# A change to a kernel

A Trainium2 kernel in Tile. Each change is traced through the code before it is run; then its result is given, and at the end why.

## The inputs

From the reference program:

~~~python
kernel_name = 'mk_adj_resnorm_d2_adj_256_068f74'
~~~

The reference program's inputs, by name, type and shape:

~~~text
x: float32 [2708, 256]
adj: float32 [2708, 2708]
L0_gnn_W1: float32 [64, 256]
L0_gnn_W2: float32 [64, 64]
L0_gnn_W3: float32 [64, 256]
L0_gnn_U1: float32 [2, 256, 256]
L0_gnn_U2: float32 [2, 256, 256]
L0_gnn_ln_g: float32 [256]
L0_gnn_ln_b: float32 [256]
L1_gnn_W: float32 [4, 256, 64]
L1_gnn_a: float32 [4, 128, 1]
~~~

## The kernel

This version passes the check below. Parts that the changes do not touch are left out, as marked.

~~~python
from contextlib import ExitStack
import concourse.bass as bass
import concourse.tile as tile
from concourse import mybir
from concourse.masks import make_identity
from concourse._compat import with_exitstack
F32 = mybir.dt.float32
BF16 = mybir.dt.bfloat16
I32 = mybir.dt.int32
AF = mybir.ActivationFunctionType
ALU = mybir.AluOpType
AX = mybir.AxisListType
PSUM = bass.MemoryType.PSUM
P = 128
TOP_P = 0.9
LN_EPS = 1e-5
NEG_SLOPE = 0.2
CHUNK = 512
CHUNKS_0, SORTED_0 = 16, 56
CHUNKS_1, SORTED_1 = 28, 48
SEGS = 7
GUESS = (-15.51493, 1.904322, -0.01908268)
STEP = (0.8376, 6.606, 0.9177, 3.68, 3.28)
JUMP = (0.665, 13.0, 0.2)
NARROW = 26.0
SPEND_BETWEEN, SPEND_1 = 14, (12, 11, 11, 12, 11, 11)
HELD, WAITING = 6, 4
SIDE = 32
LN2 = 0.6931471805599453
Z_LOW, Z_HIGH = 1e-25, 1e30
# ... lines 31 to 47 left out
):
    nc = tc.nc
    N, D = x.shape
    DA = w1T.shape[1]
    STEPS = u1T.shape[0]
    H, _, FO = gat_w.shape
    DC = D // P
    NT = (N + P - 1) // P
    rows = [P] * 16 + [110] * 6
    assert sum(rows) == N and len(rows) == NT
    off = [sum(rows[:t]) for t in range(NT + 1)]
    chunks = [(c, min(CHUNK, N - c)) for c in range(0, N, CHUNK)]
    HT = NT // 2
# ... lines 61 to 67 left out
    const = ctx.enter_context(tc.tile_pool(name="const", bufs=1))
    small = ctx.enter_context(tc.tile_pool(name="small", bufs=4))
    def by_tile(dst, src, nt0=0, nt1=NT):
        t = nt0
        while t < nt1:
            u = t
            while u < nt1 and rows[u] == rows[t]:
                u += 1
            nc.sync.dma_start(
                dst[: rows[t], t - nt0 : u - nt0, :],
                src[off[t] : off[u]].rearrange("(t p) d -> p t d", p=rows[t]),
            )
            t = u
    HALF, PAIRS = D // 2, NT // 2
    xe = const.tile([P, NT, D + 2], F32, name="xe")
    for one in (HALF, D + 1):
        nc.gpsimd.memset(xe[:, :, one : one + 1], 1.0)
    wx = const.tile([P, DC, D + 2 * H], F32, name="wx")
    ident = const.tile([P, P], F32, name="ident")
    make_identity(nc, ident)
    minus_half = const.tile([P, 1], F32, name="minus_half")
    nc.gpsimd.memset(minus_half, -0.5)
    sb, tj, s_src = (const.tile([P, NT, H], F32, name=k) for k in ("sb", "tj", "s_src"))
    kept = ctx.enter_context(tc.tile_pool(name="kept", bufs=1, space=bass.MemoryType.DRAM))
    vd = [kept.tile([P, D], F32, name=f"v_{t}") for t in range(NT)]
    xd = kept.tile([P, NT, D], F32, name="xd")
    bad = const.tile([1, 1], I32, name="bad")
    g_sb = const.tile([P, D], F32, name="g_sb")
    b_sb = const.tile([P, D], F32, name="b_sb")
    LATE = 3
    x_late = const.tile([P, LATE, D], F32, name="x_late")
    engines = {nc.tensor.engine, nc.scalar.engine, nc.vector.engine, nc.gpsimd.engine}
    def load_x(dst):
        step = 4
        for t0 in range(0, NT, step):
            by_tile(dst[:, t0:, 0:D], x, t0, min(t0 + step, NT))
    def layernorm(dst, src, m):
        st = small.tile([P, 6], F32, name="ln_st")
        nc.vector.bn_stats(st[:m], src)
        mv = small.tile([P, 2], F32, name="ln_mv")
        nc.vector.bn_aggr(mv[:m], st[:m])
        ve = small.tile([P, 1], F32, name="ln_ve")
        nc.vector.tensor_scalar(ve[:m], mv[:m, 1:2], LN_EPS, None, op0=ALU.add)
        rs = small.tile([P, 1], F32, name="ln_rs")
# ... lines 112 to 116 left out
    def layernorm_beside(dst, src, m):
        col = {k: small.tile([P, 1], F32, name=f"lb_{k}")[:m] for k in ("nm", "sq", "rs", "nb")}
        nm, sq, rs, nb = col.values()
        nc.scalar.activation(dst, src, AF.Copy, accum_out=sq)
        nc.gpsimd.tensor_scalar(nm, sq, -1.0 / D, None, op0=ALU.mult)
        yield
        nc.scalar.activation(dst, src, AF.Square, bias=nm, accum_out=sq)
        nc.gpsimd.tensor_scalar(sq, sq, 1.0 / D, LN_EPS, op0=ALU.mult, op1=ALU.add)
        nc.gpsimd.tensor_tensor(rs, sq, minus_half[:m], op=ALU.pow)
        nc.gpsimd.tensor_mul(nb, nm, rs)
        yield
        nc.scalar.activation(dst, src, AF.Identity, scale=rs, bias=nb)
    def sources(t, pool, room, queue=nc.sync, src=None):
# ... lines 130 to 134 left out
        xT = pool.tile([P, DC, P], F32, name="xT")
# ... lines 136 to 146 left out
        vt = pool.tile([P, D], F32, name="cs")
# ... lines 148 to 153 left out
    def norms(t, hh, xt):
        m = rows[t]
        yield from layernorm(hh, hh, m)
        nc.gpsimd.tensor_mul(hh, hh, g_sb[:m])
        nc.gpsimd.tensor_add(hh, hh, xt[:m])
        yield
        yield from layernorm(hh, hh, m)
        yield
        yield
    GT = 8
    spans = [list(range(g, min(g + GT, NT))) for g in range(0, NT, GT)]
    GW = GT * rows[0]
    assert all(rows[t] == rows[span[0]] for span in spans for t in span)
    shared = [
        kept.tile([len(span) * H, rows[span[0]]], F32, name=f"shared{g}")
        for g, span in enumerate(spans)
    ]
    line = const.tile([GT * H, P], F32, name="line")
    def share(g, tr):
        span, m = spans[g], rows[spans[g][0]]
        k = len(span) * H
        nc.tensor.transpose(
            tr[:k, 0, :m],
            s_src[:m, span[0] : span[-1] + 1, :].rearrange("p t h -> p (t h)"), ident[:m, :m],
        )
        nc.scalar.activation(line[:k, :m], tr[:k, 0, :m], AF.Exp, scale=1.0 - NEG_SLOPE)
        nc.sync.dma_start(shared[g], line[:k, :m])
    def spread(g, r):
        lines = shared[g].rearrange("(t h) m -> h t m", h=H)
        n = len(spans[g]) * rows[spans[g][0]]
        for k in range(2):
            for h in range(2):
                nc.sync.dma_start(
                    r[k][:, h, :n].rearrange("p (t m) -> p t m", t=len(spans[g])),
                    lines[2 * k + h].partition_broadcast(P),
                )
    first = list(range(GT, NT - LATE)) + list(range(GT)) + list(range(NT - LATE, NT))
    def neighbours(g, j, adjp):
        k = rows[j]
        i0, i1 = off[spans[g][0]], off[spans[g][-1] + 1]
        bar = adjp.tile([P, NT - HT, P], F32, name="blk")
        bar = bar.rearrange("p t d -> p (t d)")[:k, : i1 - i0]
        nc.sync.dma_start(bar, adjT[off[j] : off[j + 1], i0:i1])
        nc.scalar.activation(bar, bar, AF.Sign)
        nc.scalar.activation(bar, bar, AF.Square)
        if j in spans[g]:
            own = bar[:, off[j] - i0 : off[j + 1] - i0]
            nc.vector.tensor_tensor(own, own, ident[:k, :k], op=ALU.max)
        return bar
    def room(pool):
        return [
            pool.tile([P, N], F32, name="e")[:, : 2 * GW].rearrange("p (h i) -> p h i", h=2)
            for _ in range(2)
        ]
    def turned(e, m, n, pool, ps, copy):
        grp = groups[n]
        tr = ps.tile([P, 4, P], F32, name="tr")
        for q, t in enumerate(grp):
            nc.tensor.transpose(
                tr[: rows[t], q, :m], e[:m, off[t] : off[t + 1]], ident[:m, :m]
            )
        eT = pool.tile([P, 4, P], F32, name="eT")
        k = rows[grp[0]]
        copy(eT[:k, : len(grp), :m], tr[:k, : len(grp), :m])
        return eT
    def weigh(acc, ahead, m, value, turn_next, between=None):
        for n, grp in enumerate(groups):
            eT, ahead = ahead, turn_next(n + 1)
            for q, t in enumerate(grp):
                nc.tensor.matmul(
                    acc, eT[: rows[t], q, :m], value(t),
                    start=(t == 0), stop=(t == NT - 1),
                )
            if between:
                between(n)
        return ahead
    def general_layer0():
        with ExitStack() as l0:
            rowp = l0.enter_context(tc.tile_pool(name="rowp", bufs=2))
            w0 = l0.enter_context(tc.tile_pool(name="w0", bufs=1))
            w1_sb = w0.tile([P, DC, DA], F32, name="w1_sb")
            w3_sb = w0.tile([P, DC, DA], F32, name="w3_sb")
            w2_sb = w0.tile([P, DA], F32, name="w2_sb")
            u_sb = w0.tile([P, STEPS, 2, DC, D], F32, name="u_sb")
# ... lines 238 to 246 left out
            NB = 24
            halves = w0.tile([P, NB], F32, name="halves")
            for k in range(NB):
                nc.gpsimd.memset(halves[:, k : k + 1], 2.0 ** (-k))
            keep = l0.enter_context(tc.tile_pool(name="keep", bufs=1))
            ep = l0.enter_context(tc.tile_pool(name="ep", bufs=2))
            wk = l0.enter_context(tc.tile_pool(name="wk", bufs=1))
            tpp = l0.enter_context(tc.tile_pool(name="tpp", bufs=4))
            adjp = l0.enter_context(tc.tile_pool(name="adjp", bufs=2))
            ps_lg = l0.enter_context(tc.tile_pool(name="ps_lg", bufs=2, space=PSUM))
            ps_tr = l0.enter_context(tc.tile_pool(name="ps_tr", bufs=2, space=PSUM))
            ps_ac = l0.enter_context(tc.tile_pool(name="ps_ac", bufs=2, space=PSUM))
            ps_sm = l0.enter_context(tc.tile_pool(name="ps_sm", bufs=2, space=PSUM))
            qT = keep.tile([P, N], F32, name="qT")
            kT = keep.tile([P, N], F32, name="kT")
            xf1 = keep.tile([P, NT, D], F32, name="xf1")
            xa1 = keep.tile([P, NT, D], F32, name="xa1")
            rinv = keep.tile([P, NT], F32, name="rinv")
            def project(s, t, src):
                m = rows[t]
                lo, hi = s * DA, (s + 1) * DA
                tp = ps_sm.tile([P, DC, P], F32, name="sm")
                for c in range(DC):
                    nc.tensor.transpose(tp[:, c, :m], src[:m, c * P : (c + 1) * P], ident[:m, :m])
                xT = rowp.tile([P, DC, P], F32, name="xT")
                nc.scalar.copy(xT[:, :, :m], tp[:, :, :m])
                pj = ps_sm.tile([P, 3, P], F32, name="sm")
# ... lines 274 to 279 left out
                h1 = rowp.tile([P, P], F32, name="h1")
                nc.scalar.copy(h1[lo:hi, :m], pj[lo:hi, 0, :m])
                nc.scalar.copy(kT[lo:hi, off[t] : off[t + 1]], pj[lo:hi, 1, :m])
                nc.tensor.matmul(
                    pj[lo:hi, 2, :m], w2_sb[lo:hi, :], h1[lo:hi, :m], start=True, stop=True
                )
                nc.scalar.copy(qT[lo:hi, off[t] : off[t + 1]], pj[lo:hi, 2, :m])
            def scores(s, t):
                m = rows[t]
                lo, hi = s * DA, (s + 1) * DA
                e = ep.tile([P, N], F32, name="e")
                for c0, w in chunks:
                    lg = ps_lg.tile([P, CHUNK], F32, name="lg")
                    nc.tensor.matmul(
                        lg[:m, :w], qT[lo:hi, off[t] : off[t + 1]], kT[lo:hi, c0 : c0 + w],
                        start=True, stop=True,
                    )
                    nc.scalar.copy(e[:m, c0 : c0 + w], lg[:m, :w])
                nmx = small.tile([P, 1], F32, name="nmx")
                nc.vector.tensor_reduce(nmx[:m], e[:m], axis=AX.X, op=ALU.max, negate=True)
                z = small.tile([P, 1], F32, name="z")
                nc.scalar.activation(e[:m], e[:m], AF.Exp, bias=nmx[:m], accum_out=z[:m])
                tau = small.tile([P, 1], F32, name="tau")
                nc.vector.tensor_scalar(tau[:m], z[:m], TOP_P, None, op0=ALU.mult)
                return e, tau
            def top_p(t, e, tau):
                m = rows[t]
                cand = small.tile([P, 1], F32, name="cand")
                mass = small.tile([P, 1], F32, name="mass")
                hit = small.tile([P, 1], F32, name="hit")
                nc.vector.memset(cand, 2.0 ** (-15 + 8))
                def evaluate():
                    scr = wk.tile([P, N], F32, name="scr")
                    nc.vector.scalar_tensor_tensor(
                        scr[:m], e[:m], cand[:m], e[:m],
                        op0=ALU.is_ge, op1=ALU.mult, accum_out=mass[:m],
                    )
# ... lines 317 to 327 left out
                bits = small.tile([P, NB], F32, name="bits")
# ... lines 329 to 346 left out
                same = wk.tile([P, N], BF16, name="same")
                n_same = small.tile([P, 1], F32, name="n_same")
# ... lines 349 to 352 left out
                ntheta = small.tile([P, 1], F32, name="ntheta")
                nc.vector.tensor_scalar(ntheta[:m], theta[:m], -1.0, None, op0=ALU.mult)
                rth = small.tile([P, 1], F32, name="rth")
                nc.vector.reciprocal(rth[:m], theta[:m])
                above = small.tile([P, 1], F32, name="above")
# ... lines 358 to 360 left out
                need = small.tile([P, 1], F32, name="need")
# ... lines 362 to 364 left out
                count = wk.tile([P, N], F32, name="scr")
# ... lines 366 to 375 left out
                rden = small.tile([P, 1], F32, name="rden")
                nc.vector.reciprocal(rden[:m], mass[:m])
                return rden
            def attend(t, e, rden, cur, dst):
                m = rows[t]
                ac = ps_ac.tile([P, CHUNK], F32, name="ac")
                def turn_next(n):
                    return turned(e, m, n, tpp, ps_tr, nc.scalar.copy) if n < len(groups) else None
                weigh(ac[:m, :D], turn_next(0), m, lambda j: cur[: rows[j], j, 0:D], turn_next)
                nc.scalar.activation(dst, ac[:m, :D], AF.Copy, scale=rden[:m])
            def walk(s, t, dst):
                m = rows[t]
                blk = adjp.tile([P, NT, P], F32, name="blk")
                by_tile(blk[:, :, :m], adjT[:, off[t] : off[t + 1]])
                cur, w = (xe, D + 1) if s == 0 else (xf1, D)
                ac = ps_ac.tile([P, CHUNK], F32, name="ac")
# ... lines 392 to 397 left out
                if s == 0:
                    rsum = small.tile([P, 1], F32, name="rsum")
                    nc.vector.tensor_scalar(rsum[:m], ac[:m, D : D + 1], 1.0, None, op0=ALU.add)
                    nc.vector.reciprocal(r, rsum[:m])
                own = rowp.tile([P, D], F32, name="own")
                nc.vector.tensor_add(own[:m], ac[:m, :D], cur[:m, t, 0:D])
                nc.vector.tensor_scalar(dst, own[:m], r, None, op0=ALU.mult)
            def finish(t, xf2, xa2):
                m = rows[t]
                terms = (xf1[:m, t, :], xa1[:m, t, :], xf2[:m], xa2[:m])
                yT = rowp.tile([P, STEPS * 2 * DC, P], F32, name="yT")
                for n in range(STEPS):
                    tp = ps_sm.tile([P, 2 * DC, P], F32, name="sm")
# ... lines 411 to 417 left out
                zp = ps_ac.tile([P, CHUNK], F32, name="ac")
# ... lines 419 to 425 left out
                hh = rowp.tile([P, D], F32, name="hh")
# ... lines 427 to 434 left out
            for s in range(STEPS):
                cur = xe if s == 0 else xa1
                ahead = scores(s, 0)
                for t in range(NT):
# ... lines 439 to 444 left out
                    else:
                        xf = rowp.tile([P, D], F32, name="xf2")
                        xa = rowp.tile([P, D], F32, name="xa2")
# ... lines 448 to 454 left out
            for t in range(NT):
                for _ in sources(t, rowp, lambda: ps_tr.tile([P, 4, P], F32, name="tr")):
                    pass
    def fast_layer0(ep, adjp):
        l0 = ExitStack()
        heldp, finp, rowp, tpp, w0, keep, sortp, keepb, wk = (
            l0.enter_context(tc.tile_pool(name=name, bufs=bufs))
            for name, bufs in (
                ("heldp", HELD), ("finp", 2), ("rowp", 2), ("tpp", 3), ("w0", 1),
                ("keep", 1), ("sortp", 1), ("keepb", 1), ("wk", 1),
            )
        )
        BW = PAIRS * P
        ps_lg, ps_wk, ps_at, ps_tr = (
            l0.enter_context(tc.tile_pool(name=name, bufs=bufs, space=PSUM))
            for name, bufs in (("ps_lg", 2), ("ps_wk", 1), ("ps_at", 1), ("ps_tr", 1))
        )
        HN = N // 2
# ... lines 473 to 476 left out
        u_sb = w0.tile([P, 2, DC, STEPS, D], F32, name="u_sb")
        wkqk = w0.tile([P, DC, 3, DA], F32, name="wkqk")
        tmp = heldp.tile([P, D], F32, name="xa1")
        w1_raw = tmp[:, 0:P].rearrange("p (c e) -> p c e", c=DC)
        w2_sb = tmp[:DA, P : P + DA]
        w1_sb = heldp.tile([P, D], F32, name="xa1")[:DA].rearrange("p (c d) -> p c d", c=DC)
# ... lines 483 to 486 left out
        xm = keep.tile([P, NT, D], F32, name="xm")
        load_x(xm)
        for s in range(STEPS):
            for k, u in enumerate((u1T, u2T)):
                nc.sync.dma_start(u_sb[:, k, :, s], u[s].rearrange("(c p) e -> p c e", p=P))
        nc.sync.dma_start(g_sb, ln_g.partition_broadcast(P))
        nc.sync.dma_start(b_sb, ln_b.partition_broadcast(P))
        def constant(name, value, width=1, pool=w0):
            c = pool.tile([P, width], F32, name=name)
            nc.gpsimd.memset(c, value)
            return c
# ... lines 498 to 502 left out
        place = w0.tile([P, 8], F32, name="place")
# ... lines 504 to 512 left out
        wants = const.tile([P, NT, SEGS], F32, name="wants")
        haves = const.tile([P, NT, SEGS], F32, name="haves")
        nc.gpsimd.memset(wants, 0.0)
        nc.gpsimd.memset(haves, 0.0)
        ba = keepb.tile([P, NT, D], F32, name="ba")
        qT = keep.tile([P, N], F32, name="qT")
        dram = l0.enter_context(tc.tile_pool(name="dram", bufs=1, space=bass.MemoryType.DRAM))
        c1 = [dram.tile([P, D], F32, name=f"c1_{t}") for t in range(NT)]
        c2 = [dram.tile([P, D], F32, name=f"c2_{t}") for t in range(NT)]
        c3 = {t: dram.tile([P, D], F32, name=f"c3_{t}") for t in range(NT - WAITING)}
        kT = [wk.tile([P, HN], F32, name="junk"), keep.tile([P, HN], F32, name="kT1")]
        rinv = keep.tile([P, NT], F32, name="rinv")
        BLOCKS = ("D11", "S2", "S3", "S1", "D22", "S4")
        mixed = {
            (key, i): dram.tile([P, PAIRS * rows[2 * i]], F32, name=f"{key}_{i}")
            for key in BLOCKS for i in range(PAIRS)
        }
        xmd = dram.tile([P, NT, D], F32, name="xmd")
# ... lines 531 to 537 left out
        def free_bank():
            if walking:
                return ps_lg.tile([P, 2, CHUNK], F32, name="lg")[:, 0].rearrange(
                    "p (a b) -> p a b", a=4
                )
            turns_taken[0] ^= 1
            return ps_wk.tile([P, CHUNK], F32, name=f"walk{turns_taken[0]}").rearrange(
                "p (a b) -> p a b", a=4
            )
        J_PARTS = ((0, 8, P), (8, PAIRS, 110))
        def compact(flat, m):
            return flat[:, : PAIRS * m].rearrange("p (j d) -> p j d", d=m)
        def new_block(m):
            blk = adjp.tile([P, NT - HT, P], F32, name="blk")
            return compact(blk.rearrange("p t d -> p (t d)"), m)
        def fetch(dst, t, odd):
            cols = adjT[:, off[t] : off[t + 1]]
            for j0, j1, k in J_PARTS:
                src = cols[off[2 * j0] : off[2 * j1]].rearrange(
                    "(j two p) d -> two p j d", two=2, p=k
                )
                nc.sync.dma_start(dst[:k, j0:j1, :], src[odd])
        def put(key, i, src):
            to = compact(mixed[key, i], rows[2 * i])
            for j0, j1, k in J_PARTS:
                nc.sync.dma_start(to[:k, j0:j1, :], src[:k, j0:j1, :])
        def get(key, i, dst):
            at = compact(mixed[key, i], rows[2 * i])
            for j0, j1, k in J_PARTS:
                nc.sync.dma_start(dst[:k, j0:j1, :], at[:k, j0:j1, :])
        def mixes():
            pieces_ = ((0, 4, P), (4, 8, P), (8, PAIRS, 110))
            def load(i):
                m = rows[2 * i]
                b11, b21, b22 = (new_block(m) for _ in range(3))
                both = wk.tile([P, 2 * BW], F32, name="scr")
                b12, n = compact(both[:, :BW], m), compact(both[:, BW:], m)
                if i == 0:
                    for b in (b11, b21, b22, b12):
                        nc.gpsimd.memset(b[:, :, 0:1], 0.0)
                for b, t, odd in (
                    (b11, 2 * i, 0), (b21, 2 * i + 1, 0), (b22, 2 * i + 1, 1), (b12, 2 * i, 1)
                ):
                    fetch(b, t, odd)
                return b11, b12, b21, b22, n
# ... lines 583 to 608 left out
        def query_weights():
            tr = free_bank()
            for c in range(DC):
                nc.tensor.transpose(tr[:DA, c, :], w1_raw[:, c, :], ident)
            nc.vector.tensor_copy(w1_sb, tr[:DA, 0:DC, :])
            for c in range(DC):
                tr = free_bank()
                nc.tensor.matmul(
                    tr[:, 0, :DA], w1_sb[:, c, :], w2_sb, start=True, stop=True
                )
                nc.vector.tensor_copy(wkqk[:, c, 1], tr[:, 0, :DA])
# ... lines 620 to 633 left out
        def turn(src, m, tp, copy, xT=None):
            if xT is None:
                xT = rowp.tile([P, DC, P], F32, name="xT")
            for c in range(DC):
                nc.tensor.transpose(
                    tp[:, c, :m], src[:m, c * P : (c + 1) * P], ident[:m, :m]
                )
            copy(xT[:, :, :m], tp[:, 0:DC, :m])
            return xT
        def scores(s, t):
            m = rows[t]
            cols = slice(off[t], off[t + 1])
            e = ep.tile([P, N], F32, name="e")
            halves = e.rearrange("p (h n) -> p h n", h=2)
            zp = small.tile([P, 3], F32, name="zp")
            for n, (c0, w) in enumerate(pieces):
                lg = ps_lg.tile([P, 2, CHUNK], F32, name="lg")
# ... lines 651 to 668 left out
        def new(name, m):
            return small.tile([P, 1], F32, name=name)[:m]
        def tally(t, e, rth, func, name):
            m = rows[t]
            acc = new(name, m)
            junk = wk.tile([P, HN], F32, name="junk").bitcast(BF16)
            nc.scalar.activation(
                junk[:m], e[:m], func, scale=rth, bias=minus1[:m], accum_out=acc
            )
            return acc
# ... lines 679 to 700 left out
            nc.gpsimd.tensor_mul(g, g, pos)
            nc.gpsimd.tensor_scalar(g, g, 1.0 + STEP[0], STEP[3], op0=ALU.add, op1=ALU.min)
            nc.gpsimd.tensor_scalar(g, g, STEP[2], None, op0=ALU.max)
            nc.gpsimd.tensor_tensor(g, g, power[:m], op=ALU.pow)
            nc.gpsimd.tensor_mul(rth1, rth, g)
            sign = tally(t, e, rth1, AF.Sign, "sign")
            yield
            over = tally(t, e, rth1, AF.Relu, "over")
            yield
            return rth1, sign, over
        def bound(t, e, z, tau, rth, sign, over):
            m = rows[t]
            inv, kept, g, hi, huge = (new(k, m) for k in ("inv", "kept", "g", "hi", "huge"))
            nc.vector.tensor_scalar(
                inv, sign, 0.5, N / 2 + 0.5, op0=ALU.mult, op1=ALU.add
            )
            nc.vector.reciprocal(inv, inv)
            nc.vector.scalar_tensor_tensor(
                kept, tau, rth, over, op0=ALU.mult, op1=ALU.subtract
            )
            nc.vector.tensor_scalar(g, kept, -JUMP[0], JUMP[1], op0=ALU.mult, op1=ALU.add)
            nc.vector.tensor_scalar(g, g, inv, 1.0 + JUMP[0], op0=ALU.mult, op1=ALU.add)
            nc.vector.tensor_scalar(g, g, JUMP[2], None, op0=ALU.max)
            nc.vector.reciprocal(hi, rth)
            nc.vector.scalar_tensor_tensor(hi, hi, g, g, op0=ALU.mult, op1=ALU.mult)
            nc.vector.tensor_scalar(huge, kept, NARROW, 1e38, op0=ALU.is_lt, op1=ALU.mult)
            nc.vector.tensor_add(hi, hi, huge)
            low, rest = new("low", m), new("rest", m)
            scr = wk.tile([P, N], F32, name="scr")
            nc.vector.scalar_tensor_tensor(
                scr[:m], e[:m], hi, e[:m], op0=ALU.is_lt, op1=ALU.mult, accum_out=low
            )
            nc.vector.tensor_sub(rest, low, z)
            nc.vector.tensor_add(rest, rest, tau)
            return scr, rest
        def candidates(s, t, src):
            m = rows[t]
            size = -(-N // parts[s])
            cand = sortp.tile([P, CHUNKS_1, 8], F32, name="cand")[:m, : parts[s]]
            for n in range(parts[s]):
                if n == parts[s] // 2:
                    yield
                nc.vector.max(cand[:, n, :], src[:m, n * size : min(N, (n + 1) * size)])
            return cand
        def settle(s, t, e, cand, tau):
            m = rows[t]
            want = sorted_[s]
            _, nxt, most, above, left = (f[:m, t : t + 1] for f in facts[s])
            nc.vector.tensor_reduce(most, cand[:, :, 7], axis=AX.X, op=ALU.max)
            flat = cand.rearrange("p n k -> p (n k)")
            work = sortp.tile([P, CHUNKS_1 * 8], F32, name="work")[:m, : parts[s] * 8]
            top = sortp.tile([P, SORTED_0], F32, name="top")[:m, :want]
            for k in range(0, want, 8):
                nc.vector.max(top[:, k : k + 8], work if k else flat)
                if k + 8 < want:
                    nc.vector.match_replace(work, top[:, k : k + 8], work if k else flat, 0.0)
            sums = sortp.tile([P, SORTED_0], F32, name="sums")[:m, :want]
            nc.vector.tensor_tensor_scan(sums, top, top, 0.0, op0=ALU.add, op1=ALU.max)
            nc.vector.scalar_tensor_tensor(
                sums, sums, tau, top, op0=ALU.subtract, op1=ALU.is_ge, accum_out=left
            )
            nc.vector.tensor_tensor_reduce(
                sums, sums, top, 1.0, 0.0, op0=ALU.mult, op1=ALU.max, accum_out=nxt
            )
            nc.vector.tensor_scalar(
                sums, top, nxt, None, op0=ALU.is_gt, op1=ALU.add, accum_out=above
            )
            key = e
            if s:
                yield
                need = new("need", m)
                upto = small.tile([P, SEGS], F32, name="upto")[:m]
                nc.vector.tensor_add(need, above, left)
                nc.vector.tensor_scalar(
                    need, need, -1.0, float(want), op0=ALU.mult, op1=ALU.add
                )
                nc.vector.tensor_scalar(work, flat, nxt, None, op0=ALU.is_equal)
                nc.vector.tensor_reduce(
                    haves[:m, t], work.rearrange("p (s k) -> p s k", s=SEGS),
                    axis=AX.X, op=ALU.add,
                )
                nc.vector.tensor_tensor_scan(
                    upto, haves[:m, t], haves[:m, t], 0.0, op0=ALU.add, op1=ALU.max
                )
                nc.vector.tensor_sub(upto, haves[:m, t], upto)
                nc.vector.tensor_scalar(wants[:m, t], upto, need, None, op0=ALU.add)
                few = sortp.tile([P, SEGS, 8], F32, name="few")[:m]
                none = sortp.tile([P, SEGS, 8], F32, name="none")[:m]
                nc.vector.tensor_tensor(
                    few, place[:m].unsqueeze(1).to_broadcast([m, SEGS, 8]),
                    wants[:m, t].unsqueeze(2).to_broadcast([m, SEGS, 8]), op=ALU.is_lt,
                )
                nc.vector.tensor_scalar(none, few, -1.0, None, op0=ALU.add)
                nc.vector.scalar_tensor_tensor(
                    few, few, nxt, none, op0=ALU.mult, op1=ALU.add
                )
                yield
                key = wk.tile([P, N], F32, name="scr")
                for k in range(SEGS):
                    cut = slice(k * seg, min(N, (k + 1) * seg))
                    nc.vector.match_replace(key[:m, cut], few[:, k, :], e[:m, cut], 3e38)
            yield
            den, rden = new("den", m), new("rden", m)
            nc.vector.scalar_tensor_tensor(
                e[:m], key[:m], nxt, e[:m], op0=ALU.is_gt, op1=ALU.mult, accum_out=den
            )
            nc.vector.reciprocal(rden, den)
            return rden
        def search(s, t):
            e, z, tau = yield from scores(s, t)
            if s:
                seen = yield from survey(t, e, z, tau)
                src, rest = bound(t, e, z, tau, *seen)
            else:
                src, rest = e, tau
            yield
            cand = yield from candidates(s, t, src)
            yield
            ready[t] = e, (yield from settle(s, t, e, cand, rest))
        def halves_of(t, m):
            return xe[:m, t, :].rearrange("p (h c) -> p h c", h=2)[:, :, 0:HALF]
        second = slice(HALF + 1, D + 1)
        flat = xm.rearrange("p t d -> p (t d)")
        t3 = flat[:, : PAIRS * HALF].rearrange("p (j c) -> p j c", c=HALF)
        t2, t4 = (
            flat[:, k * PAIRS * HALF : (k + 1) * PAIRS * HALF].rearrange("p (j c) -> p j c", c=HALF)
            for k in (1, 2)
        )
        fourth = flat[:, 3 * PAIRS * HALF :]
        def operand(odd, cols, j0, j1):
            return xe[:, 2 * j0 : 2 * j1, :].rearrange("p (j two) c -> p j two c", two=2)[
                :, :, odd, cols
            ]
        def blend(name, j0, j1, k):
            b11, b12 = operand(0, slice(0, HALF), j0, j1)[:k], operand(0, second, j0, j1)[:k]
            b21, b22 = operand(1, slice(0, HALF), j0, j1)[:k], operand(1, second, j0, j1)[:k]
            u3, u2, u4 = t3[:k, j0:j1], t2[:k, j0:j1], t4[:k, j0:j1]
            if name == "T3":
                nc.vector.tensor_sub(u3, b22, b12)
            elif name == "T2":
                nc.vector.tensor_add(u2, u3, b11)
            elif name == "T1":
                nc.gpsimd.tensor_sub(b12, b12, b11)
            else:
                nc.gpsimd.tensor_sub(u4, b21, u2)
        MOVING = {
            "B11": lambda j, k, w: xe[:k, 2 * j, 0:w],
            "B21": lambda j, k, w: xe[:k, 2 * j + 1, 0:w],
            "B22": lambda j, k, w: xe[:k, 2 * j + 1, second],
            "T1": lambda j, k, w: xe[:k, 2 * j, HALF + 1 : HALF + 1 + w],
            "T2": lambda j, k, w: t2[:k, j, :],
            "T3": lambda j, k, w: t3[:k, j, :],
            "T4": lambda j, k, w: t4[:k, j, :],
        }
        PHASES = (
            ("D11", "B11", 0, True), ("S2", "T2", 1, True), ("A12", "B21", 0, False),
            ("S3", "T3", 1, False), ("S1", "T1", 0, True), ("D22", "T4", 1, True),
            ("S4", "B22", 0, False),
        )
        def walks():
            queue = [(s, i, n) for s in range(STEPS) for i in range(PAIRS) for n in range(7)]
            def load(s, i, n):
                if (s * PAIRS * 7 + i * 7 + n) % 4 == 3:
                    blk = compact(fourth, rows[2 * i])
                else:
                    blk = new_block(rows[2 * i])
                key = PHASES[n][0]
                if key == "A12":
                    fetch(blk, 2 * i, 1)
                else:
                    get(key, i, blk)
                return blk
            def beside(s, t):
                m = rows[t]
                if s and t >= NT - LATE:
                    ca = x_late[:, t - NT + LATE, :]
                    nc.gpsimd.memset(ca[:, 0:1], 0.0)
                else:
                    ca = finp.tile([P, D], F32, name="ca", bufs=4)
                if not s:
                    nc.sync.dma_start(ca[:m], c1[t][:m])
                    return ca, None
                cb = finp.tile([P, D], F32, name="cb")
                nc.sync.dma_start(ca[:m], x[off[t] : off[t + 1], :])
                nc.sync.dma_start(cb[:m], c2[t][:m])
                if t in c3:
                    assert t in stored
                    held[t] = finp.tile([P, D], F32, name="cc")
                    nc.sync.dma_start(held[t][:m], c3[t][:m])
                return ca, cb
            AHEAD = 3
            blocks = [load(*queue[at]) for at in range(AHEAD)]
            walking.append(True)
            yield
            for at, (s, i, n) in enumerate(queue):
                a, b = 2 * i, 2 * i + 1
                m = rows[a]
                _, name, bank, start = PHASES[n]
                while s and (owing & {(t, 0) for t in (NT - 2, NT - 1)} or (n and blending)):
                    yield True
                blk = blocks.pop(0)
                if at + AHEAD < len(queue):
                    blocks.append(load(*queue[at + AHEAD]))
                if n == 0:
                    use = {}
                    xa, xb = (rowp.tile([P, D], F32, name="xw", bufs=4) for _ in range(2))
                if start:
                    use[bank] = ps_wk.tile([P, CHUNK], F32, name=f"walk{(bank + i) % 2}")
                if n == (3 if s else 0):
                    aside = {t: beside(s, t) for t in (a, b)}
                w = HALF + 1 if s == 0 and n in (0, 2, 4) else HALF
                ac = use[bank][:m, :w]
                for j in range(PAIRS):
                    k = rows[2 * j]
                    nc.tensor.matmul(
                        ac, blk[:k, j, :], MOVING[name](j, k, w),
                        start=start and j == 0, stop=j == PAIRS - 1, skip_group_check=True,
                    )
                    if j == PAIRS - 1:
                        left = ac[:, :HALF]
                        if n == 0:
                            nc.scalar.copy(p1[:m], left)
                        elif n == 1:
                            nc.vector.tensor_add(y1[:m], left, p1[:m])
                        elif n == 2:
                            nc.scalar.copy(xa[:m, :HALF], left)
                        elif n == 3:
                            nc.vector.tensor_add(y2[:m], left, p1[:m])
                        elif n == 4:
                            nc.vector.tensor_add(xb[:m, HALF:], left, y2[:m])
                        elif n == 5:
                            nc.vector.tensor_add(xb[:m, :HALF], left, y2[:m])
                        else:
                            nc.vector.tensor_add(xa[:m, HALF:], left, y1[:m])
                        if s == 0 and n in (2, 4):
                            t = a if n == 2 else b
                            nc.vector.reciprocal(rinv[:m, t : t + 1], ac[:, HALF : HALF + 1])
                        if (s, i) == (0, PAIRS - 1):
                            if n in (2, 4, 6):
                                return_rows(n)
                            for t, xw, h in {
                                2: ((a, xa, 0),), 5: ((b, xb, 0),), 6: ((b, xb, 1), (a, xa, 1))
                            }.get(n, ()):
                                owing.add((t, h))
                                doing.append(last_rows(t, xw[:m], aside[t][0], h))
                                next(doing[-1])
                            if n == 6:
                                blending.append(True)
                                doing.append(reblend())
                        else:
                            for t, xw, last in ((b, xb, 5), (a, xa, 6)):
                                if n == last:
                                    doing.append((after_walk0, finish)[s](t, xw[:m], *aside[t]))
                                    next(doing[-1])
                    yield
            walked.append(True)
        def return_rows(n):
            assert len(rows_kept) == NT - 2
            odd, cols = {2: (None, slice(0, HALF)), 4: (0, second), 6: (1, second)}[n]
            src = slice(0, HALF) if n == 2 else slice(HALF, D)
            for t0, t1, k in ((0, 16, P), (16, NT - 2, 110)):
                dst, rows_ = xe[:k, t0:t1, cols], xmd[:k, t0:t1, src]
                if odd is not None:
                    dst, rows_ = (
                        v.rearrange("p (j two) c -> p j two c", two=2)[:, :, odd]
                        for v in (dst, rows_)
                    )
                nc.sync.dma_start(dst, rows_)
        def reblend():
            for name in ("T3", "T2"):
                blend(name, *J_PARTS[0])
            while owing:
                yield
            for name in ("T3", "T2"):
                blend(name, *J_PARTS[1])
            for name in ("T1", "T4"):
                for part in J_PARTS:
                    blend(name, *part)
            blending.clear()
        def after_walk0(t, xw, ca, _):
            m = rows[t]
            yield
            nc.gpsimd.tensor_scalar(xw, xw, rinv[:m, t : t + 1], None, op0=ALU.mult)
            nc.gpsimd.tensor_add(xw, xw, ca[:m])
            nc.gpsimd.dma_start(xmd[:m, t], xw)
            rows_kept.append(t)
        def last_rows(t, xw, ca, h):
            m, cols = rows[t], slice(h * HALF, (h + 1) * HALF)
            yield
            nc.gpsimd.tensor_scalar(
                xw[:, cols], xw[:, cols], rinv[:m, t : t + 1], None, op0=ALU.mult
            )
            nc.gpsimd.tensor_add(halves_of(t, m)[:, h, :], xw[:, cols], ca[:m, cols])
            owing.remove((t, h))
        pair = []
        def after_attention0(t, xa):
            m = rows[t]
            yield
            if t % 2 == 0:
                pair[:] = [rowp.tile([P, DC, 2 * P], F32, name="xT2", bufs=1)]
            both = pair[0]
            xT = both[:, :, m * (t % 2) : m * (t % 2 + 1)]
            tp = free_bank()
            turn(xa, m, tp, nc.scalar.copy, xT)
            yield
            if t % 2:
                pj = free_bank().rearrange("p a b -> p (a b)")
                project(1, off[t - 1], 2 * m, pj, both, nc.scalar.copy, nc.scalar.copy)
                yield
            terms2(t, xT)
        def terms1(t, xT):
            m = rows[t]
            cy = free_bank().rearrange("p a b -> p (a b)")
            for c in range(DC):
                nc.tensor.matmul(
                    cy[:m], xT[:, c, :], u_sb[:, 0, c].rearrange("p s e -> p (s e)"),
                    start=(c == 0), stop=(c == DC - 1),
                )
            cs = rowp.tile([P, D], F32, name="cs")
            nc.scalar.copy(cs[:m], cy[:m, 0:D])
            nc.scalar.copy(
                halves_of(t, m), cy[:m, D : 2 * D].rearrange("p (h c) -> p h c", h=2)
            )
            nc.gpsimd.dma_start(c1[t][:m], cs[:m])
        def terms2(t, xT):
            m = rows[t]
            cy = free_bank().rearrange("p a b -> p (a b)")
            for c in range(DC):
                nc.tensor.matmul(
                    cy[:m], xT[:, c, :m], u_sb[:, 1, c].rearrange("p s e -> p (s e)"),
                    start=(c == 0), stop=(c == DC - 1),
                )
            cs = rowp.tile([P, D], F32, name="cs")
            nc.scalar.copy(cs[:m], cy[:m, 0:D])
            nc.scalar.copy(ba[:m, t, :], cy[:m, D : 2 * D])
            nc.gpsimd.dma_start(c2[t][:m], cs[:m])
        def finish(t, xw, ca, cb):
            m = rows[t]
            yield
            nc.scalar.activation(xw, xw, AF.Copy, scale=rinv[:m, t : t + 1])
            while t not in held or (t >= NT - LATE and not walked):
                yield
            late = t >= NT - LATE
            xt = xe[:m, t, 0:D] if late else lines[t % len(lines)][:m]
            nc.gpsimd.tensor_add(xt, ca[:m], cb[:m])
            nc.gpsimd.tensor_add(xt, xt, xw)
            nc.gpsimd.tensor_add(xt, xt, held.pop(t)[:m])
            nc.gpsimd.tensor_add(ca[:m], ca[:m], b_sb[:m])
            if not late:
                yield
                yield from norms(t, xt, ca)
                yield from sources(t, rowp, free_bank, src=xt)
                nc.sync.dma_start(xd[:m, t], xt)
        going, doing, stored, owing = [], [], set(), set()
        early, walked, blending, begun, rows_kept = [], [], [], [], []
        ready, held = {}, {}
        stream, mixing = walks(), mixes()
        owed = [0]
        def advance(parts):
            for g in list(parts):
                if next(g, parts) is parts:
                    parts.remove(g)
        def slot(spend, begin=None):
            advance(going)
            if begin and begin[1] < NT:
                going.append(search(*begin))
                next(going[-1])
            advance(doing)
            if begun:
# ... lines 1070 to 1075 left out
        def step(s, cur, spend):
            turned_first = None
            for t in range(NT):
                m = rows[t]
                e, rden = ready[t]
                ac = ps_at.tile([P, CHUNK], F32, name="att")
# ... lines 1082 to 1088 left out
                def between(n):
                    last = n == len(groups) - 1
                    if last:
                        xa = heldp.tile([P, D], F32, name="xa1")
                        nc.scalar.activation(xa[:m], ac[:m, :D], AF.Copy, scale=rden)
                        if s and t in c3:
                            nc.gpsimd.dma_start(c3[t][:m], xa[:m])
                            stored.add(t)
                        elif s:
                            held[t] = xa
                        else:
                            doing.append(after_attention0(t, xa))
# ... lines 1101 to 1110 left out
                def turn_next(n):
                    u = t + n // len(groups)
                    if u == NT:
                        return None
                    return turned(ready[u][0], rows[u], n % len(groups), tpp, ps_tr, nc.scalar.copy)
# ... lines 1116 to 1120 left out
        def layer1_weights():
            tmp = wk.tile([P, N], F32, name="scr")
# ... lines 1123 to 1125 left out
            for c in range(DC):
                nc.sync.dma_start(
                    wg[:, c], gat_w[:, c * P : (c + 1) * P, :].rearrange("h p o -> p h o")
                )
            nc.sync.dma_start(
                ga.rearrange("p h o -> p (h o)"),
                gat_a.rearrange("h o u -> (h o u)").partition_broadcast(P),
# ... lines 1133 to 1144 left out
        def turn_x(grp):
            k = rows[grp[0]]
            w, c0 = k * len(grp), off[grp[0]]
            tp = ps_lg.tile([P, 2, CHUNK], F32, name="lg")
            for c in range(DC):
# ... lines 1150 to 1157 left out
        with tc.manual_schedule(engines=engines):
# ... lines 1159 to 1170 left out
            for n in range(10):
                slot(0, (0, n // 4) if n in (0, 4, 9) else None)
                for t in range(n * NT // 10, (n + 1) * NT // 10):
                    terms1(t, x_turned[:, :, off[t] : off[t + 1]])
            layer1_weights()
            begun.append(True)
# ... lines 1177 to 1188 left out
        def verdict(room):
            good = small.tile([P, 2, NT], F32, name="good")
            for s, r in enumerate(sorted_):
                z, nxt, most, above, left = facts[s]
                ok, more = good[:, s, :], small.tile([P, NT], F32, name="more")
# ... lines 1194 to 1228 left out
            total = small.tile([P, 1], F32, name="total")
# ... lines 1230 to 1241 left out
    def layer1(ep, adjp, r=None, verdict=None, early=()):
        l1 = ExitStack()
        DEEP = 3
        pp, rp, *pj, keep, keep_first = (
            l1.enter_context(tc.tile_pool(name=name, bufs=bufs))
# ... lines 1247 to 1251 left out
        ps_u = l1.enter_context(tc.tile_pool(name="ps_u", bufs=2, space=PSUM))
        ps_v = [
            [
                l1.enter_context(tc.tile_pool(name=f"ps_v{k}{c}", bufs=1, space=PSUM))
# ... lines 1256 to 1259 left out
        def bank(k, c):
            return ps_v[k][c].tile([P, CHUNK], F32, name=f"acc{k}_{c}")
        v = {}
        for t in reversed(first):
            v[t] = (keep_first if t in first[:4] else keep).tile([P, H, FO], F32, name=f"v{t}")
        def aux():
            return ps_u.tile([P, H, P], F32, name="aux")
        def settle(g, t, val, den, u, last):
            m = rows[t]
            cols = slice(off[t] - off[spans[g][0]], off[t + 1] - off[spans[g][0]])
            for q in range(2):
                nc.tensor.transpose(u[:m, q, :], val[:, q, cols], ident)
            nc.tensor.transpose(u[:m, 2, :], den[:, cols], ident)
            rden = small.tile([P, H], F32, name="rden")
# ... lines 1274 to 1276 left out
            res = pp.tile([P, H, FO], F32, name="res", bufs=5)
# ... lines 1278 to 1291 left out
            o = pp.tile([P, D], F32, name="o")[:m]
            if last:
                st = small.tile([P, 6], F32, name="ln_st")[:m]
                mv = small.tile([P, 2], F32, name="ln_mv")[:m]
                ve, rs, nb = (small.tile([P, 1], F32, name=f"ln_{k}")[:m] for k in ("ve", "rs", "nb"))
# ... lines 1297 to 1302 left out
                nc.scalar.activation(o, flat, AF.Identity, scale=rs, bias=nb)
                nc.sync.dma_start(out[off[t] : off[t + 1], :], o)
                return
            yield from layernorm_beside(o, flat, m)
            yield
            nc.scalar.dma_start(out[off[t] : off[t + 1], :], o)
        fast = r is not None
        if r is None:
# ... lines 1311 to 1318 left out
        for span in spans:
            gw = off[span[-1] + 1] - off[span[0]]
            cuts.append([(c, min(CHUNK, gw - c)) for c in range(0, gw, CHUNK)])
        targets, masks, probs, acc = {0: r}, {}, {}, {}
        def mask(n):
            if n < len(order):
                g, _, j = order[n]
                if g == 0:
                    (nc.sync if n < DEEP else nc.scalar).dma_start(
                        v[j][: rows[j]].rearrange("p h o -> p (h o)"), vd[j][: rows[j]]
                    )
                masks[n] = early[n] if n < len(early) else neighbours(g, j, adjp)
        def weights(n):
            if n < len(order):
                g, _, j = order[n]
                k, gw = rows[j], off[spans[g][-1] + 1] - off[spans[g][0]]
                probs[n] = [pj[n % DEEP].tile([P, GW], F32, name=f"pt{h}") for h in range(H)]
                bar = masks.pop(n)
                for h, pt in enumerate(probs[n]):
                    nc.vector.scalar_tensor_tensor(
                        pt[:k, :gw], targets[g][h // 2][:k, h % 2, :gw], tj[:k, j, h : h + 1],
                        bar, op0=ALU.max, op1=ALU.mult,
                    )
        def values(n, heads):
            g, at, j = order[n]
            k, at = rows[j], dict(start=(at == 0), stop=(at == NT - 1), skip_group_check=True)
            for c, (c0, w) in enumerate(cuts[g]):
                for h in heads:
                    for o in range(0, FO, SIDE):
                        to = h % 2 * FO + o
                        nc.tensor.matmul(
                            acc[h // 2][c][to : to + SIDE, :w],
                            v[j][:k, h, o : o + SIDE], probs[n][h][:k, c0 : c0 + w], **at,
                        )
        def denominators(n):
            g, at, j = order[n]
            k, at = rows[j], dict(start=(at == 0), stop=(at == NT - 1), skip_group_check=True)
            for c, (c0, w) in enumerate(cuts[g]):
                for h in range(H):
                    nc.tensor.matmul(
                        acc[2][c][h * SIDE : (h + 1) * SIDE, :w],
                        sb[:k, j, h : h + 1].to_broadcast([k, SIDE]),
                        probs[n][h][:k, c0 : c0 + w], **at,
                    )
            del probs[n]
        def prepared(t):
# ... lines 1365 to 1367 left out
            h2 = pp.tile([P, D], F32, name="h2", bufs=LATE)[:m]
            for src, dst in ((hh, h2), (h2, hh)):
# ... lines 1370 to 1372 left out
                st = small.tile([P, 6], F32, name="ln_st")[:m]
                mv = small.tile([P, 2], F32, name="ln_mv")[:m]
                ve, rs, nb = (small.tile([P, 1], F32, name=f"ln_{k}")[:m] for k in ("ve", "rs", "nb"))
# ... lines 1376 to 1392 left out
        def beside(g, i):
# ... lines 1394 to 1401 left out
            if fast and (g, i) == (0, 12):
                nc.gpsimd.memset(xe[:, 0 : NT - LATE, 0:1], 0.0)
                for t0, t1 in ((0, 16), (16, NT - LATE)):
                    nc.sync.dma_start(
                        xe[: rows[t0], t0:t1, 0:D], xd[: rows[t0], t0:t1, :]
                    )
# ... lines 1408 to 1410 left out
            if i == NT // 2 and g + 1 < len(spans):
# ... lines 1412 to 1414 left out
                else:
                    targets[g + 1] = [rp.tile([P, 2, GW], F32, name=f"r{q}") for q in range(2)]
# ... lines 1417 to 1421 left out
        for n in range(0, len(order), 2):
# ... lines 1423 to 1432 left out
            if last:
                val = pp.tile([P, 2, GW], F32, name="val", bufs=1)
                den = pp.tile([P, GW], F32, name="den", bufs=1)
# ... lines 1436 to 1464 left out
    with ExitStack() as both:
        adjp = both.enter_context(tc.tile_pool(name="adjp", bufs=3))
        ep = both.enter_context(tc.tile_pool(name="ep", bufs=3))
# ... lines 1468 to 1471 left out
    with tc.If(flag > 0):
        general_layer0()
        with ExitStack() as again:
            adjp = again.enter_context(tc.tile_pool(name="adjp", bufs=3))
            ep = again.enter_context(tc.tile_pool(name="ep", bufs=3))
            layer1(ep, adjp)
_ARGS = [
# ... lines 1479 to 1491 left out
_OUT = ((2708, 256), "float32")
def kernel(**inputs):
# ... lines 1494 to 1500 left out
    for name, source, order in _ARGS:
# ... lines 1502 to 1504 left out
        args.append(
            nc.dram_tensor(
# ... lines 1507 to 1511 left out
    args.append(nc.dram_tensor("out_0_dram", shape, dt, kind="ExternalOutput").ap())
# ... lines 1513 to 1517 left out
~~~

## The check

Each version is built for the chip and then run in the instruction-level simulator with its race detector on. The run must end, and the outputs must be finite and agree with the reference within bounds. A version can fail by a data race, a semaphore race, a deadlock, NaN or inf, wrong values, a read of memory that it has not written, or a refusal by the build. The simulator fills memory that was never written with NaN and refuses most reads of bytes that still belong to an earlier tile. Tile gives a tile its slot at its first write; tiles of one tag take their slots in the order in which the code first writes them, while other ready work may be reordered; a deadlock over slots is found when the kernel is built.

## Change 1, to the kernel above

~~~diff
--- before.py
+++ after.py
@@ -878,15 +878,15 @@
                 else:
                     ca = finp.tile([P, D], F32, name="ca", bufs=4)
                 if not s:
-                    nc.sync.dma_start(ca[:m], c1[t][:m])
+                    nc.gpsimd.dma_start(ca[:m], c1[t][:m])
                     return ca, None
-                cb = finp.tile([P, D], F32, name="cb")
-                nc.sync.dma_start(ca[:m], x[off[t] : off[t + 1], :])
-                nc.sync.dma_start(cb[:m], c2[t][:m])
+                cb = finp.tile([P, D], F32, name="cb", bufs=3)
+                nc.gpsimd.dma_start(ca[:m], x[off[t] : off[t + 1], :])
+                nc.gpsimd.dma_start(cb[:m], c2[t][:m])
                 if t in c3:
                     assert t in stored
                     held[t] = finp.tile([P, D], F32, name="cc")
-                    nc.sync.dma_start(held[t][:m], c3[t][:m])
+                    nc.gpsimd.dma_start(held[t][:m], c3[t][:m])
                 return ca, cb
             AHEAD = 3
             blocks = [load(*queue[at]) for at in range(AHEAD)]
~~~

### Trace

1. The diff has one hunk, in `beside`.
 - The `ca` load from `c1[t]` (s = 0) moves from the sync to the gpsimd queue.
 - `cb` (pool `finp`, default 2 buffers) gets `bufs=3`: one more `[P, D]` F32 slot.
 - The s = 1 loads of `ca` from `x`, `cb` from `c2[t]` and `cc` from `c3[t]` move to gpsimd. Shapes, indices and the `cc` (2) and `ca` (4) counts stay.

2. Legality. Each moved copy is F32 DRAM to F32 SBUF, with no cast and no transpose. The Trainium skill's DMA page lets GpSimd issue plain copies; only a plain transpose is tied to SP/ACT. `c1`, `c2` and `c3` are DRAM, so GpSimd touches no PSUM.

3. Who writes the sources? `terms1` issues `nc.gpsimd.dma_start(c1[t][:m], cs[:m])`, `terms2` stores `c2[t]`, and `between` stores `c3[t]` before `stored.add(t)`. Loads and stores now share a queue. Could a load read before its store lands? The DMA page says one queue does not order this and a completion wait is needed. Tile tracks the RAW on the DRAM tile and generates that semaphore, and `assert t in stored` fixes the trace order for `c3`. This closes on the tracked dependency, not on the queue.

4. Gpsimd is in the `engines` set given to `manual_schedule`; sync is not. Taking that set as kept in written order, a gpsimd load waiting for a slot blocks later gpsimd work. The question is whether any load waits on a slot whose last reader is written later on gpsimd.

5. `ca`, s = 0, four slots. Pair i takes two at n = 0. Pair 0 uses slots 0 and 1, pair 1 slots 2 and 3, pair 2 reuses pair 0's. Pair 0's readers are the adds in `after_walk0`, started at n = 5 and n = 6 and resumed once. Pair 1's seven phases lie between, 77 yields. With spends of 11 to 14 that is several slots, each calling `advance(doing)`. For pair 10, `last_rows` releases through `owing.remove`; s = 1 phases with n > 0 wait while `blending`, and `reblend` clears that only after `owing` empties. The s = 1 `beside` is at n = 3, so these adds precede it.

6. `cc`, s = 1, two slots. Pair 1 at n = 3 needs pair 0's `cc` adds. `finish` starts at n = 5 for b and n = 6 for a. After one yield the `held` test passes for t < 18, and the adds with `cb` and `held.pop(t)` follow together. The next `beside` is four phases later, about 44 yields or three slots, so the adds are written first. The last such pair is 8 (t = 16, 17).

7. `ca`, s = 1. The reader in `norms` comes after a layernorm, so it is held longer, but reuse is two pairs off, about eleven phases. For t ≥ 19 `ca` is `x_late`, with no rotation. Its gpsimd `memset` of column 0 overlaps the DMA, which is a tracked WAW.

8. `cb` at the tail is the sharp case. `late = t >= NT - LATE` covers t = 19, 20, 21, and `finish` holds those until `walked`. Thus `cb`(19) is not read until the walk ends, while pair 10's `beside` runs inside it. With two slots `cb`(21) would wait for `cb`(19), whose add is written later on the same queue: a cycle. With three, `cb`(20) takes the slot of `cb`(16), and `cb`(21) that of `cb`(18). Neither is late.

9. Is `finish(18)` written before pair 10, n = 3? It starts at the end of pair 9, n = 6, three phases earlier, and needs `held[18]` from attention. Pair 8's `beside` at n = 3 asserted 17 in `stored`; pair 10's is 14 phases later, about 14 slots at these spends, and one tile has six groups. So `held[18]` should exist by then, and one further advance writes the add. `slot` and parts of `step` are left out, so exact pacing is not shown.

10. Later loads: at pair 10, n = 3, the last block (n = 6) is appended before `beside`, on sync, so nothing there is starved.

11. Space: growth is 256 × 4 = 1024 bytes per partition in `finp`. Several tiles of the phase are in omitted lines, so a total cannot be formed; the large visible ones leave the budget rather full. This stays a residual risk.

12. Ranking: no certain fault. The riskiest access is the `cb`(21) load on the in-order gpsimd queue, closed by `bufs=3` pointing it at `cb`(18). Remaining doubts are space and the pacing of `finish(18)`. The forecast is a pass.

Verdict before the run: it passes the check (chance of passing: 70 in 100).

### Result

The version passed the check.

## Why change 1 passed

A near version deadlocked:

~~~text
DeadlockException: Deadlock detected!
Tile cb_12136 (needed by I-12138, InstDMACopy from kernel.py::885) is waiting for a slot of tag 'cb' (without tag= or offset=, a tile's tag is its name) of pool 'finp' (bufs=2); all of that tag's slots are held by cb_11770, cb_12132.
Tile blk_12410 (needed by I-12411, InstDMACopy from kernel.py::196) is waiting for a slot of tag 'blk' (without tag= or offset=, a tile's tag is its name) of pool 'adjp' (bufs=3); all of that tag's slots are held by blk_12128, blk_12301, blk_12305.
If the tiles on a line above must be live at the same time, raise bufs= for their tag or give some of them another tag.
  line 1513, in kernel: with _tile.TileContext(nc) as tc:
~~~

From that version to this one:

~~~diff
--- before.py
+++ after.py
@@ -881,5 +881,5 @@
                     nc.gpsimd.dma_start(ca[:m], c1[t][:m])
                     return ca, None
-                cb = finp.tile([P, D], F32, name="cb")
+                cb = finp.tile([P, D], F32, name="cb", bufs=3)
                 nc.gpsimd.dma_start(ca[:m], x[off[t] : off[t + 1], :])
                 nc.gpsimd.dma_start(cb[:m], c2[t][:m])
~~~

The easiest place to break is the last `cb` load of the second walk. The set `engines` lists `nc.gpsimd.engine` and not sync. `finish` waits on `while t not in held or (t >= NT - LATE and not walked):`, so the `nc.gpsimd.tensor_add(xt, ca[:m], cb[:m])` of t = 19 is written only after the walk ends, after the load of `cb` for t = 21 on the same engine.

With two slots that load would need the slot of t = 19, whose release stands behind it. The near version reports this: `cb_12136`, needed by I-12138, waits on `cb_11770` and `cb_12132`. These are likely t = 21, 19 and 20; the id spacing of 4 fits rows with t of 18 or more, which take no `cc` tile and load; a row with them would give 6. The stall on `blk_12410` is likely a consequence.

With the added `bufs=3`, t = 20 reuses the slot of t = 16 and t = 21 that of t = 18, neither being late. The in-order reading of gpsimd under `manual_schedule` comes from the code's engine set and fits the message; the build and the run confirm the three-slot version.

On a chip. No chip run of this version is shown, and a pass in the simulator leaves that open.

The trace in hindsight. The forecast was right. Step 8 decided it: it found the two-slot cycle between t = 21 and t = 19 before the near run was shown, and followed three slots to t = 16 and 18. The near message agrees, with the mapping to tile numbers likely. One count in step 6 is off: `finish` for a starts at the end of n = 6, so three phases, about 34 yields and not 44, lie before the next pair's `beside` at n = 3; that is still about three slots, and the conclusion holds. Step 4 took the meaning of the engine set as given, and the pacing in steps 5, 6 and 9 rested on the left-out parts of `slot` and `step`. The pass settles the pacing doubt of step 9 for this build and the space doubt of step 11, whose growth recounts to 256 × 4 = 1024 bytes per partition.

To carry over. When loads move to an engine kept in written order by `manual_schedule`, follow each tag's slots by hand to the last trips and check that no load needs a slot whose last reader is written later on that same engine.
